# A change to a kernel

A Trainium2 kernel in Tile. Each change is traced through the code before it is run; then its result is given, and at the end why.

## The inputs

From the reference program:

~~~python
kernel_name = 'mk_flamingo_gated_d2_seqx_r4_b9a48d'
~~~

The reference program's inputs, by name, type and shape:

~~~text
x: float32 [16, 112, 256]
ctx_1024: float32 [16, 375, 256]
g_xattn: float32 [2]
g_ffn: float32 [2]
L0_xattn_Wq: float32 [16, 256, 16]
L0_xattn_bq: float32 [16, 16]
L0_xattn_Wk: float32 [16, 256, 16]
L0_xattn_bk: float32 [16, 16]
L0_xattn_Wv: float32 [16, 256, 16]
L0_xattn_bv: float32 [16, 16]
L0_xattn_Wo: float32 [256, 256]
L0_xattn_bo: float32 [256]
L0_ffn_router_w: float32 [256, 14]
L0_ffn_rms_w: float32 [14, 256]
L0_ffn_w1: float32 [14, 256, 512]
L0_ffn_w2: float32 [14, 512, 256]
L0_ffn_rms_w_s: float32 [2, 256]
L0_ffn_w1_s: float32 [2, 256, 512]
L0_ffn_w2_s: float32 [2, 512, 256]
L1_xattn_Wq: float32 [256, 256]
L1_xattn_bq: float32 [256]
L1_xattn_Wk: float32 [256, 256]
L1_xattn_bk: float32 [256]
L1_xattn_Wv: float32 [256, 256]
L1_xattn_bv: float32 [256]
L1_xattn_Wo: float32 [256, 256]
L1_xattn_bo: float32 [256]
L1_ffn_router_w: float32 [4, 256]
L1_ffn_rn_g: float32 [256]
L1_ffn_rn_b: float32 [256]
L1_ffn_w1: float32 [4, 256, 512]
L1_ffn_ln_g: float32 [4, 512]
L1_ffn_ln_b: float32 [4, 512]
L1_ffn_w2: float32 [4, 512, 256]
L1_ffn_on_g: float32 [256]
L1_ffn_on_b: float32 [256]
~~~

## The kernel

This version passes the check below. Parts that the changes do not touch are left out, as marked.

~~~python
from contextlib import ExitStack
import concourse.bass as bass
import concourse.tile as tile
from concourse import mybir
# ... lines 5 to 10 stand in the diff
PSUM = bass.MemoryType.PSUM
P = 128
B, TQ, S, D = 16, 112, 375, 256
KD = D // P
N = B * TQ
NT = N // P
SC = 125
NSC = S // SC
NH, HD = 16, 16
HP = 32
NQ = 4
ER, ES = 14, 2
# ... lines 23 to 28 stand in the diff
_n = 0
# ... lines 30 to 36 stand in the diff
    _n += _w
NCOLS = _n
NROWS = 4 * D + 4
@with_exitstack
# ... lines 41 to 47 stand in the diff
    keep = ctx.enter_context(tc.tile_pool(name="keep", bufs=1))
    wpool = ctx.enter_context(tc.tile_pool(name="wpool", bufs=3))
    work = ctx.enter_context(tc.tile_pool(name="work", bufs=3))
    def bc(ap, shape):
        return ap.unsqueeze(len(ap.shape)).to_broadcast(shape)
    def load(src, shape, name):
        t = const.tile(shape, F32, tag=name, name=name)
# ... lines 55 to 63 stand in the diff
        nc.scalar.dma_start(out=x_sb[:, i : i + 2, :], in_=x_t[:, i : i + 2, :])
    wv0_sb = load(wv0, [P, KD, D], "wv0")
# ... lines 66 to 73 stand in the diff
    wk1_sb = load(wk1, [P, KD, D], "wk1")
    wv1_sb = load(wv1, [P, KD, D], "wv1")
    wo1_sb = load(wo1, [P, KD, D], "wo1")
    def col(name, j=0, n=1):
        c = COLS[name] + j
        return cols_sb[:, c : c + n]
    ident = const.tile([P, P], F32, tag="ident", name="ident")
    make_identity(nc, ident)
    eps = const.tile([P, 2], F32, tag="eps", name="eps")
    nc.vector.memset(eps[:, 0:1], EPS)
    nc.vector.memset(eps[:, 1:2], RMS_EPS)
# ... lines 85 to 90 stand in the diff
    for j, g in enumerate((0, 1, 3, 3)):
        nc.vector.tensor_scalar(
            rowsg[:, j, :], rows_sb[:, j * D : (j + 1) * D], tg[:, g : g + 1], None, ALU.mult
        )
    def stats_of(mv, i, src):
        st = work.tile([P, 6], F32, tag="bnst", name="bnst")
        nc.vector.bn_stats(st, src)
        nc.vector.bn_aggr(mv[:, i, :], st)
    def small(name, w=NT):
        return work.tile([P, w], F32, tag=name, name=name, bufs=2)
    def rstd_of(mv):
        std, rstd = small("std"), small("rstd")
        nc.scalar.activation(std, mv[:, :, 1], AF.Sqrt, bias=eps[:, 0:1])
        nc.vector.reciprocal(rstd, std)
        return rstd
    def again(mv, rstd, which):
        ms, rt, inv = small("ms"), small("rt"), small("inv")
        nc.vector.tensor_mul(ms, rstd, rstd)
        nc.vector.tensor_mul(ms, ms, mv[:, :, 1])
# ... lines 110 to 121 stand in the diff
                )
                for k in range(KD):
                    nc.tensor.transpose(pt[:, k, j, :], xn[:, k * P : (k + 1) * P], ident)
            nc.scalar.copy(
# ... lines 126 to 137 stand in the diff
        nc.vector.tensor_reduce(sm, g, AX.X, ALU.add)
        nc.vector.reciprocal(sm, sm)
# ... lines 140 to 146 stand in the diff
            nc.vector.tensor_reduce(top, left, AX.X, ALU.max)
# ... lines 148 to 168 stand in the diff
        for i in range(NT):
            nc.gpsimd.tensor_add(x_sb[:, i, :], x_sb[:, i, :], rowsg[:, j, :])
    def out_proj(pool, tag, i, oT, wo_sb, g, mv):
        po = pool.tile([P, D], F32, tag=tag, name="po")
        for k in range(KD):
            nc.tensor.matmul(
                po, oT[:, k, i * P : (i + 1) * P], wo_sb[:, k, :],
                start=(k == 0), stop=(k == KD - 1),
            )
        nc.vector.scalar_tensor_tensor(
            x_sb[:, i, :], po, tg[:, g : g + 1], x_sb[:, i, :], ALU.mult, ALU.add
        )
        stats_of(mv, i, x_sb[:, i, :])
    blocks = [(t, min(4, NT - t)) for t in range(0, NT, 4)]
    mv0 = mv_tile("mv0")
    for i in range(NT):
        stats_of(mv0, i, x_sb[:, i, :])
    rstd0 = rstd_of(mv0)
    mv1 = mv_tile("mv1")
    with tc.tile_pool(name="a0", bufs=2) as a0, tc.tile_pool(
        name="a0_s", bufs=2, space=PSUM
    ) as ps_s, tc.tile_pool(name="a0_t", bufs=2, space=PSUM) as ps_t, tc.tile_pool(
        name="a0_mm", bufs=1, space=PSUM
    ) as ps_mm, tc.tile_pool(name="a0_o", bufs=1, space=PSUM) as ps_o:
        oT = keep.tile([P, KD, N], F32, tag="oT", name="oT0")
        xT = keep.tile([P, KD, N], F32, tag="xT", name="xT")
        vas = []
        for j in range(2):
            t = a0.tile([SC, NSC, NH, HP], F32, tag=f"va{j}", name=f"va{j}", bufs=1)
            nc.gpsimd.memset(t, 0.0)
            nc.gpsimd.memset(t[:, :, :, HD : HD + 1], 1.0)
            vas.append(t)
        bqs = a0.tile([P, NQ], F32, tag="bqs", name="bqs", bufs=1)
        nc.vector.tensor_scalar(bqs, col("bq0", 0, NQ), HD**-0.5, None, ALU.mult)
        G = 4
        kts, qts = {}, {}
        def bank(early):
            if early:
                return ps_s.tile([P, 2, 512], F32, tag="s", name="pearly")[:, 0, :]
            return ps_mm.tile([P, 512], F32, tag="mm", name="pmm")
        def keys(b, c, early=False):
            if c == 0:
                kts[b] = a0.tile([P, KD, S], F32, tag="kt", name="kt")
# ... lines 212 to 218 stand in the diff
        def values(b, s0, n, early=False):
            pv = bank(early)[:SC].rearrange("p (j d) -> p j d", d=D)
            for j in range(n):
# ... lines 222 to 228 stand in the diff
                nc.vector.tensor_copy(
                    vas[b % 2][:, s0 + j, :, 0:HD],
                    pv[:, j, :].rearrange("p (h k) -> p h k", k=HD),
                )
        def queries(b0, c, early=False):
            if c == 0:
                qts[b0 // G] = a0.tile([P, NQ, G * TQ], F32, tag="qt", name="qt")
            pq = bank(early)[:, : G * TQ]
            for k in range(KD):
                nc.tensor.matmul(
                    pq, wq0_sb[:, k, c * P : (c + 1) * P],
                    xT[:, k, b0 * TQ : (b0 + G) * TQ],
                    start=(k == 0), stop=(k == KD - 1),
                )
            nc.scalar.activation(
                qts[b0 // G][:, c, :], pq, AF.Identity, bias=bqs[:, c : c + 1], scale=HD**-0.5
            )
        def turned(i, early=False):
            pt = bank(early).rearrange("p (k j t) -> p k j t", k=KD, j=2)
            for j in range(2):
                xn = work.tile([P, D], F32, tag="xn", name="xn")
                nc.vector.tensor_scalar(
                    xn, x_sb[:, i + j, :], mv0[:, i + j, 0:1], rstd0[:, i + j : i + j + 1],
                    ALU.subtract, ALU.mult,
                )
                for k in range(KD):
                    nc.tensor.transpose(pt[:, k, j, :], xn[:, k * P : (k + 1) * P], ident)
                nc.gpsimd.tensor_add(x_sb[:, i + j, :], x_sb[:, i + j, :], rowsg[:, 0, :])
            nc.scalar.copy(
                xT[:, :, i * P : (i + 2) * P], pt.rearrange("p k j t -> p k (j t)")
            )
        def scores(b, c, j0):
            sp = ps_s.tile([P, 2, 512], F32, tag="s", name="sp")
            qt, kt = qts[b // G], kts[b]
            t0 = (b % G) * TQ
            for j in range(2):
                r = (j0 + j) * HP
                nc.tensor.matmul(
                    sp[:TQ, j, :S], qt[r : r + HP, c, t0 : t0 + TQ], kt[r : r + HP, c // 2, :],
# ... lines 268 to 270 left out
            nc.vector.tensor_reduce(mx, sp[:TQ, :, :S], AX.X, ALU.max, negate=True)
            p = a0.tile([TQ, 2, S], F32, tag="p", name="p", bufs=3)
            for j in range(2):
                nc.scalar.activation(p[:, j, :], sp[:TQ, j, :S], AF.Exp, bias=mx[:, j : j + 1])
            return p
        def turn(p):
            pT = a0.tile([SC, 2, NSC * TQ], F32, tag="pT", name="pT", bufs=3)
            for j in range(2):
                pp = ps_t.tile([SC, NSC * TQ], F32, tag="t", name="pp")
                for s in range(NSC):
                    nc.tensor.transpose(
                        pp[:, s * TQ : (s + 1) * TQ], p[:, j, s * SC : (s + 1) * SC],
                        ident[:TQ, :TQ],
# ... lines 284 to 300 left out
        def first_turn(b):
            pt = bank(False)[:TQ].rearrange("p (c m) -> p c m", m=P)
            for c in range(NQ):
                nc.tensor.transpose(pt[:, c, :], outs[b][:, c, :], ident)
            ph = pt.rearrange("p c (j k) -> p (c j) k", k=HP)
            rs = a0.tile([TQ, NH], F32, tag="rs", name="rs")
            nc.vector.reciprocal(rs, ph[:, :, HD])
            o = a0.tile([TQ, NH, HD], F32, tag="o", name="o")
            nc.vector.tensor_tensor(o, ph[:, :, 0:HD], bc(rs, [TQ, NH, HD]), ALU.mult)
            outs[b] = o.rearrange("p h k -> p (h k)")
        def second_turn(b):
            pt = bank(False)[:, : KD * TQ].rearrange("p (k t) -> p k t", k=KD)
            of = outs.pop(b)
            for k in range(KD):
                nc.tensor.transpose(pt[:, k, :], of[:, k * P : (k + 1) * P], ident[:TQ, :TQ])
            for k in range(KD):
                nc.scalar.activation(
                    oT[:, k, b * TQ : (b + 1) * TQ], pt[:, k, :], AF.Identity,
                    bias=col("bv0", k),
                )
        for c in range(KD):
            keys(0, c, True)
        values(0, 0, 2, True)
        values(0, 2, 1, True)
        for i in (0, 2):
            turned(i, True)
        for c in range(NQ):
            queries(0, c, True)
        pairs = [(b, c, j0) for b in range(B) for c in range(NQ) for j0 in (0, 2)]
        NP = NQ * 2
        side = {}
        def at(step, f, *args):
            side.setdefault(step, []).append((f, args))
        def project(i):
            out_proj(ps_mm, "mm", i, oT, wo0_sb, 0, mv1)
# ... lines 336 to 341 stand in the diff
                at(n0 + 4, values, b + 1, 0, 2)
                at(n0 + 5, values, b + 1, 2, 1)
            if b % G == G - 1 and b + 1 < B:
                for c in range(NQ):
                    at(n0 + 4 + c, queries, b + 1, c)
            if b in (0, 1, 3, 5, 6):
                at(n0 + 7 if b != 3 else n0 + 6, turned, {0: 4, 1: 6, 3: 8, 5: 10, 6: 12}[b])
            at(n0 + NP + 3, first_turn, b)
            at(n0 + NP + 5, second_turn, b)
            last_of[b] = n0 + NP + 5
        for i in range(NT):
            b = ((i + 1) * P - 1) // TQ
            at(last_of[b] + 2, project, i)
        turning, applying = None, None
        po = None
        for n in range(len(pairs) + max(side) - len(pairs) + 1):
            if n < len(pairs):
                p = scores(*pairs[n])
            turned_now = (turning[0], turn(turning[1])) if turning is not None else None
            for f, args in side.get(n, ()):
                f(*args)
            if applying is not None:
                b, c, j0 = applying[0]
                if c == 0 and j0 == 0:
                    po = ps_o.tile([P, NQ, TQ], F32, tag="av", name="po")
                apply(b, c, j0, applying[1], po)
                if c == NQ - 1 and j0 == 2:
                    outs[b] = a0.tile([P, NQ, TQ], F32, tag="oS", name="oS")
                    nc.vector.tensor_copy(outs[b], po)
            applying = turned_now
            turning = (pairs[n], p) if n < len(pairs) else None
    rstd1 = rstd_of(mv1)
    rt, inv = again(mv1, rstd1, 1)
    sc1 = small("sc1")
# ... lines 376 to 384 stand in the diff
                nc.tensor.matmul(
                    pr[:, i, :], xT[:, k, i * P : (i + 1) * P], router0_sb[:, k, :],
                    start=(k == 0), stop=(k == KD - 1),
# ... lines 388 to 408 stand in the diff
                for k in range(KD):
                    nc.tensor.matmul(
                        ph[:, : n * P], a[:, k, m * P : (m + 1) * P],
                        xT[:, k, t0 * P : (t0 + n) * P],
                        start=(k == 0), stop=(k == KD - 1),
# ... lines 414 to 420 stand in the diff
                for m in range(KH):
                    nc.tensor.matmul(
# ... lines 423 to 441 stand in the diff
        name="a1_mm", bufs=3, space=PSUM
    ) as ps_mm, tc.tile_pool(name="a1_s", bufs=2, space=PSUM) as ps_s, tc.tile_pool(
        name="a1_o", bufs=1, space=PSUM
    ) as ps_o:
        oT = keep.tile([P, KD, N], F32, tag="oT", name="oT1")
        def keys_values1(b):
            kt = a1.tile([P, KD, S], F32, tag="kt1", name="kt1")
            for c in range(KD):
# ... lines 450 to 456 stand in the diff
            v = a1.tile([SC, NSC, D], F32, tag="v1", name="v1", bufs=3)
            for s in range(NSC):
# ... lines 459 to 465 stand in the diff
            return kt, v
        G = 4
        def queries1(b0):
            qt = a1.tile([P, KD, G * TQ], F32, tag="qt1", name="qt1")
            for c in range(KD):
                pq = ps_mm.tile([P, G * TQ], F32, tag="mm", name="pq1")
                for k in range(KD):
                    nc.tensor.matmul(
                        pq, wq1_sb[:, k, c * P : (c + 1) * P],
                        xT[:, k, b0 * TQ : (b0 + G) * TQ],
                        start=(k == 0), stop=(k == KD - 1),
                    )
                nc.scalar.activation(qt[:, c, :], pq, AF.Identity, bias=col("bq1", c))
            return qt
        def scores1(b, qt, kt):
            ps = ps_s.tile([TQ, S], F32, tag="s", name="ps1")
            t0 = (b % G) * TQ
            for c in range(KD):
                nc.tensor.matmul(
                    ps, qt[:, c, t0 : t0 + TQ], kt[:, c, :],
                    start=(c == 0), stop=(c == KD - 1),
                )
            mx = a1.tile([TQ, 1], F32, tag="mx1", name="mx1")
            nc.vector.tensor_reduce(mx, ps, AX.X, ALU.max, negate=True)
            nc.vector.tensor_scalar(mx, mx, D**-0.5, None, ALU.mult)
            p = a1.tile([TQ, S], F32, tag="p1", name="p1")
            sm = a1.tile([TQ, 1], F32, tag="sm1", name="sm1")
            nc.scalar.activation(p, ps, AF.Exp, bias=mx, scale=D**-0.5, accum_out=sm)
            rs = a1.tile([TQ, 1], F32, tag="rs1", name="rs1")
            nc.vector.reciprocal(rs, sm)
            return p, rs
        def attend1(b, v, p, rs):
            ppT = ps_o.tile([SC, NSC, TQ], F32, tag="pT", name="ppT")
            for s in range(NSC):
                nc.tensor.transpose(ppT[:, s, :], p[:, s * SC : (s + 1) * SC], ident[:TQ, :TQ])
            pT = a1.tile([SC, NSC, TQ], F32, tag="pT1", name="pT1")
            nc.vector.tensor_copy(pT, ppT)
            pa = ps_o.tile([TQ, D], F32, tag="av", name="pa1")
            for s in range(NSC):
                nc.tensor.matmul(
                    pa, pT[:, s, :], v[:, s, :], start=(s == 0), stop=(s == NSC - 1)
                )
            att = a1.tile([TQ, D], F32, tag="att", name="att")
            nc.vector.tensor_scalar(att, pa, rs, None, ALU.mult)
            pt = ps_o.tile([P, KD, TQ], F32, tag="ot", name="pot1")
            for k in range(KD):
                nc.tensor.transpose(pt[:, k, :], att[:, k * P : (k + 1) * P], ident[:TQ, :TQ])
            for k in range(KD):
                cut = slice(b * TQ, (b + 1) * TQ)
# ... lines 515 to 520 stand in the diff
        done = 0
        prev = None
        for b in range(B + 1):
            if b < B:
                kt, v = pending
# ... lines 526 to 531 stand in the diff
                attend1(*prev)
            prev = cur
            while done < NT and (done + 1) * P <= b * TQ:
                out_proj(ps_mm, "mm", done, oT, wo1_sb, 1, mv3)
                done += 1
    rstd3 = rstd_of(mv3)
    _, inv3 = again(mv3, rstd3, 0)
    with tc.tile_pool(name="f1", bufs=2) as f1, tc.tile_pool(
        name="f1_h", bufs=3, space=PSUM
    ) as ps_h, tc.tile_pool(name="f1_t", bufs=3, space=PSUM) as ps_t, tc.tile_pool(
        name="f1_y", bufs=2, space=PSUM
    ) as ps_y:
        xT = transposed(ps_t, "t", mv3, rstd3)
        rg = f1.tile([P, KD, E1], F32, tag="rg", name="rg", bufs=1)
        rb = f1.tile([P, KD, P], F32, tag="rb", name="rb", bufs=1)
        for k in range(KD):
            nc.vector.tensor_scalar(rg[:, k, :], router1_sb[:, k, :], col("rn_g", k), None, ALU.mult)
            nc.vector.tensor_copy(rb[:, k, :], col("rn_b", k).to_broadcast([P, P]))
        pb = ps_h.tile([P, E1], F32, tag="h", name="pb")
        for k in range(KD):
            nc.tensor.matmul(
                pb, rb[:, k, :], router1_sb[:, k, :], start=(k == 0), stop=(k == KD - 1)
            )
        rbias = f1.tile([P, E1], F32, tag="rbias", name="rbias", bufs=1)
        nc.vector.tensor_copy(rbias, pb)
        pr = ps_y.tile([P, NT, E1], F32, tag="y", name="pr1")
        for i in range(NT):
            for k in range(KD):
                nc.tensor.matmul(
                    pr[:, i, :], xT[:, k, i * P : (i + 1) * P], rg[:, k, :],
                    start=(k == 0), stop=(k == KD - 1),
                )
        sh = [P, NT, E1]
# ... lines 565 to 571 stand in the diff
            for e in range(E1):
                a = wpool.tile([P, KD, HID], F32, tag="w1", name="w1b_sb")
                nc.sync.dma_start(out=a, in_=w1b[e].rearrange("(k p) h -> p k h", p=P))
                c = wpool.tile([P, KH, D], F32, tag="w2", name="w2b_sb")
                nc.sync.dma_start(out=c, in_=w2b[e].rearrange("(k p) d -> p k d", p=P))
                for t0, n in blocks:
                    yield e, a, c, t0, n
        def normed(e, a, c, t0, n):
            zs = []
            for j in range(n):
                i = t0 + j
                ph = ps_h.tile([P, HID], F32, tag="h", name="ph1")
                for k in range(KD):
                    nc.tensor.matmul(
                        ph, xT[:, k, i * P : (i + 1) * P], a[:, k, :],
                        start=(k == 0), stop=(k == KD - 1),
                    )
                mvh = f1.tile([P, 1, 2], F32, tag="mvh", name="mvh", bufs=4)
                stats_of(mvh, 0, ph)
                r = f1.tile([P, 1], F32, tag="rh", name="rh", bufs=4)
                nc.scalar.activation(r, mvh[:, 0, 1:2], AF.Sqrt, bias=eps[:, 0:1])
                nc.vector.reciprocal(r, r)
                z = f1.tile([P, HID], F32, tag="z", name="z", bufs=8)
                nc.vector.tensor_scalar(z, ph, mvh[:, 0, 0:1], r, ALU.subtract, ALU.mult)
                zs.append(z)
            return zs
        def output1(e, a, c, t0, n, zs):
            hT = f1.tile([P, KH, 4 * P], F32, tag="hT1", name="hT1")
            for m in range(KH):
                pt = ps_t.tile([P, 4 * P], F32, tag="t", name="ptz")
                for j in range(n):
                    nc.tensor.transpose(
                        pt[:, j * P : (j + 1) * P], zs[j][:, m * P : (m + 1) * P], ident
                    )
                nc.scalar.activation(
                    hT[:, m, : n * P], pt[:, : n * P], AF.Relu,
                    bias=col("ln_b", e * KH + m), scale=col("ln_g", e * KH + m),
                )
            for j in range(n):
                i = t0 + j
                py = ps_y.tile([P, D], F32, tag="y", name="py1")
                for m in range(KH):
                    nc.tensor.matmul(
                        py, hT[:, m, j * P : (j + 1) * P], c[:, m, :],
                        start=(m == 0), stop=(m == KH - 1),
                    )
                gate = gates1[:, i, e : e + 1]
                if e == 0:
                    nc.vector.tensor_scalar(acc[:, i, :], py, gate, None, ALU.mult)
                else:
                    nc.vector.scalar_tensor_tensor(
                        acc[:, i, :], py, gate, acc[:, i, :], ALU.mult, ALU.add
                    )
                if e == E1 - 1:
                    finish(i)
        def finish(i):
            stats_of(mv4, i, acc[:, i, :])
            r = f1.tile([P, 1], F32, tag="rh", name="rf", bufs=4)
            nc.scalar.activation(r, mv4[:, i, 1:2], AF.Sqrt, bias=eps[:, 0:1])
            nc.vector.reciprocal(r, r)
            y = f1.tile([P, D], F32, tag="yf", name="yf", bufs=3)
            nc.vector.tensor_scalar(y, acc[:, i, :], mv4[:, i, 0:1], r, ALU.subtract, ALU.mult)
            nc.gpsimd.tensor_mul(y, y, rowsg[:, 2, :])
            nc.gpsimd.tensor_add(y, y, x_sb[:, i, :])
            nc.sync.dma_start(out=out[i * P : (i + 1) * P, :], in_=y)
        prev = None
        first = True
        for unit in experts1():
            zs = normed(*unit)
            if first:
                add_bias_rows(3)
                first = False
            if prev is not None:
                output1(*prev)
            prev = (*unit, zs)
# ... lines 647 to 653 stand in the diff
    import concourse.bacc as bacc
    from concourse.bass_utils import run_bass_kernel_spmd
    a = {k: np.asarray(v) for k, v in inputs.items()}
    def split(w):
        return w.reshape(KD, P, -1).transpose(1, 0, 2)
    def heads(w):
        return w.transpose(1, 0, 2).reshape(D, NH * HD)
    def slots(w):
        z = np.zeros(w.shape[:-2] + (2, 2, 4, 2, HD), w.dtype)
        v = w.reshape(w.shape[:-2] + (2, 4, 2, HD))
        for u in range(2):
            z[..., u, :, u, :] = v[..., u, :]
        return z.reshape(w.shape[:-2] + (NQ * P,))
# ... lines 667 to 672 stand in the diff
    cols = np.concatenate(
        [
            columns(slots(a["L0_xattn_bq"]), NQ),
            columns(a["L0_xattn_bk"], KD),
            columns(by_slot(a["L0_xattn_bv"].reshape(D)), KD),
# ... lines 678 to 684 stand in the diff
            columns(a["L1_ffn_ln_g"], E1 * KH),
            columns(a["L1_ffn_ln_b"], E1 * KH),
        ],
        axis=1,
    )
    rows = np.concatenate(
        [
            a["L0_xattn_bo"], a["L1_xattn_bo"], a["L1_ffn_on_g"], a["L1_ffn_on_b"],
            a["g_xattn"], a["g_ffn"],
        ]
    )[None]
    laid = {
        "x": a["x"].reshape(N, D),
        "ctxT": a["ctx_1024"].reshape(B, S, KD, P).transpose(3, 0, 2, 1),
        "wq0": split(slots(q0)),
        "wk0": split(heads(a["L0_xattn_Wk"])),
        "wv0": split(heads(a["L0_xattn_Wv"])),
        "wo0": split(by_slot(a["L0_xattn_Wo"])),
        "wq1": split(a["L1_xattn_Wq"].T),
        "wk1": split(a["L1_xattn_Wk"].T),
        "wv1": split(a["L1_xattn_Wv"].T),
        "wo1": split(a["L1_xattn_Wo"].T),
        "cols": cols,
# ... lines 708 to 715 stand in the diff
        "w2b": a["L1_ffn_w2"],
    }
    nc = bacc.Bacc("TRN2", target_bir_lowering=False, num_devices=1)
    arrays, args = {}, []
    for name in _ARGS:
        v = np.ascontiguousarray(laid[name])
        arrays[f"in_{name}_dram"] = v
        args.append(
            nc.dram_tensor(
                f"in_{name}_dram", v.shape, mybir.dt.from_np(v.dtype), kind="ExternalInput"
            ).ap()
        )
    args.append(nc.dram_tensor("out_0_dram", (N, D), F32, kind="ExternalOutput").ap())
    with tile.TileContext(nc) as tc:
        tile_flamingo(tc, *args)
    r = run_bass_kernel_spmd(nc, [arrays], core_ids=[0])
    return r.results[0]["out_0_dram"].reshape(B, TQ, D)
~~~

## The check

Each version is built for the chip and then run in the instruction-level simulator with its race detector on. The run must end, and the outputs must be finite and agree with the reference within bounds. A version can fail by a data race, a semaphore race, a deadlock, NaN or inf, wrong values, a read of memory that it has not written, or a refusal by the build. The simulator fills memory that was never written with NaN and refuses most reads of bytes that still belong to an earlier tile. Tile gives a tile its slot at its first write; tiles of one tag take their slots in the order in which the code first writes them, while other ready work may be reordered; a deadlock over slots is found when the kernel is built. The race detector takes semaphore waits and drains, with what follows from them, as order. Queue order serves between TensorE's matmuls and transposes, except in the row-tile case below; on another engine it does not order a compute instruction's write after an earlier compute instruction's read, whatever the distance. It also counts as data races, when nothing orders them, two engines on one PSUM bank and 32-partition quadrant, reads included; two matmuls from different row tiles of one tiling mode into one bank and quadrant; and two Pool instructions in which different Q7 cores both read or both write the same 16 partitions, the cores being counted from each operand's start partition. A wait on an engine's compute instruction covers its earlier compute instructions. Most reads of SBUF or PSUM bytes last written under another tensor's name are refused, padding included.

## Change 1, to the kernel above

~~~diff
--- before.py
+++ after.py
@@ -5,6 +5,7 @@
 from concourse.masks import make_identity
 from concourse._compat import with_exitstack
 F32 = mybir.dt.float32
+I32 = mybir.dt.int32
 AF = mybir.ActivationFunctionType
 ALU = mybir.AluOpType
 AX = mybir.AxisListType
@@ -23,6 +24,8 @@
 HID = 512
 KH = HID // P
 E1 = 4
+TILES0 = 2 * NT + ER - 1
+WR = KD * HID + KH * D + KD
 EPS = 1e-5
 RMS_EPS = 1.1920929e-07
 COLS = {}
@@ -30,7 +33,7 @@
 for _name, _w in (
     ("bq0", NQ), ("bk0", KD), ("bv0", KD),
     ("bq1", KD), ("bk1", KD), ("bv1", KD),
-    ("rms", (ER + ES) * KD), ("rn_g", KD), ("rn_b", KD),
+    ("rms", ES * KD), ("rn_g", KD), ("rn_b", KD),
     ("ln_g", E1 * KH), ("ln_b", E1 * KH),
 ):
     COLS[_name] = _n
@@ -41,7 +44,7 @@
 def tile_flamingo(
     ctx: ExitStack, tc: tile.TileContext,
     x, ctxT, wq0, wk0, wv0, wo0, wq1, wk1, wv1, wo1, cols, rows,
-    router0, router1, w1, w2, w1s, w2s, w1b, w2b, out,
+    router0, router1, wr, w1s, w2s, w1b, w2b, out,
 ):
     nc = tc.nc
     const = ctx.enter_context(tc.tile_pool(name="const", bufs=1))
@@ -55,9 +58,13 @@
         nc.sync.dma_start(out=t, in_=src)
         return t
     x_sb = keep.tile([P, NT, D], F32, tag="x", name="x_sb")
-    ctx_sb = keep.tile([P, B, KD, S], F32, tag="ctx", name="ctx_sb")
     x_t = x.rearrange("(i p) d -> p i d", p=P)
-    nc.sync.dma_start(out=ctx_sb[:, 0], in_=ctxT[:, 0])
+    ctx_pool = ctx.enter_context(tc.tile_pool(name="ctxp", bufs=4))
+    ctxs = {}
+    def context(b):
+        ctxs[b] = ctx_pool.tile([P, KD, S], F32, tag="ctx", name="ctx_sb")
+        nc.sync.dma_start(out=ctxs[b], in_=ctxT[:, b])
+    context(0)
     wk0_sb = load(wk0, [P, KD, D], "wk0")
     cols_sb = load(cols, [P, NCOLS], "cols")
     for i in range(0, NT, 2):
@@ -66,8 +73,7 @@
     wq0_sb = load(wq0, [P, KD, NQ * P], "wq0")
     rows_sb = load(rows.to_broadcast([P, NROWS]), [P, NROWS], "rows")
     wo0_sb = load(wo0, [P, KD, D], "wo0")
-    for b in range(1, B):
-        nc.sync.dma_start(out=ctx_sb[:, b], in_=ctxT[:, b])
+    context(1)
     router0_sb = load(router0, [P, KD, ER], "router0")
     router1_sb = load(router1, [P, KD, E1], "router1")
     wq1_sb = load(wq1, [P, KD, D], "wq1")
@@ -85,6 +91,22 @@
     revi = const.tile([P, ER], F32, tag="revi", name="revi")
     for e in range(ER):
         nc.gpsimd.memset(revi[:, e : e + 1], float(ER - e))
+    ones = const.tile([P, P], F32, tag="ones", name="ones")
+    nc.gpsimd.memset(ones, 1.0)
+    below = const.tile([P, P], F32, tag="below", name="below")
+    nc.gpsimd.affine_select(
+        out=below, in_=ones, pattern=[[1, P]], compare_op=ALU.is_gt, fill=0.0, base=0,
+        channel_multiplier=-1,
+    )
+    marks_i = const.tile([P, 48], I32, tag="marks_i", name="marks_i")
+    nc.gpsimd.iota(marks_i, pattern=[[1, 48]], base=0, channel_multiplier=0)
+    marks = const.tile([P, 48], F32, tag="marks", name="marks")
+    nc.vector.tensor_copy(marks, marks_i)
+    full_marks = const.tile([P, NT], F32, tag="fmarks", name="full_marks")
+    nc.vector.tensor_scalar(full_marks, marks[:, :NT], float(P), None, ALU.mult)
+    dram = ctx.enter_context(tc.tile_pool(name="dram", bufs=1, space=bass.MemoryType.DRAM))
+    xg = dram.tile([TILES0 * P, D], F32, tag="xg", name="xg")
+    yg = dram.tile([TILES0 * P, D], F32, tag="yg", name="yg")
     tg = const.tile([P, 4], F32, tag="tg", name="tg")
     nc.scalar.activation(tg, rows_sb[:, 4 * D : 4 * D + 4], AF.Tanh)
     rowsg = const.tile([P, 4, D], F32, tag="rowsg", name="rowsg")
@@ -110,12 +132,15 @@
         nc.scalar.activation(rt, ms, AF.Sqrt, bias=eps[:, which : which + 1])
         nc.vector.reciprocal(inv, rt)
         return rt, inv
-    def transposed(pool, tag, mv, scale):
+    def transposed(pool, tag, mv, scale, kept=None):
         xT = keep.tile([P, KD, N], F32, tag="xT", name="xT")
         for i in range(0, NT, 2):
             pt = pool.tile([P, KD, 2, P], F32, tag=tag, name="ptx")
             for j in range(2):
-                xn = work.tile([P, D], F32, tag="xn", name="xn")
+                if kept is None:
+                    xn = work.tile([P, D], F32, tag="xn", name="xn")
+                else:
+                    xn = kept[:, i + j, :]
                 nc.vector.tensor_scalar(
                     xn, x_sb[:, i + j, :], mv[:, i + j, 0:1], scale[:, i + j : i + j + 1],
                     ALU.subtract, ALU.mult,
@@ -126,12 +151,12 @@
                 xT[:, :, i * P : (i + 2) * P], pt.rearrange("p k j t -> p k (j t)")
             )
         return xT
-    def top2_gates(logits, e, tiny, scale):
+    def top2(pool, logits, e, tiny, scale):
         sh = [P, NT, e]
         def full(name):
-            return work.tile(sh, F32, tag=f"{name}{e}", name=name, bufs=1)
+            return pool.tile(sh, F32, tag=f"{name}{e}", name=name, bufs=1)
         m, sm = small("m"), small("sm")
-        g, tmp, oh, ohs = full("g"), full("tmp"), full("oh"), full("ohs")
+        g, tmp = full("g"), full("tmp")
         nc.vector.tensor_reduce(m, logits, AX.X, ALU.max)
         nc.vector.tensor_tensor(g, logits, bc(m, sh), ALU.subtract)
         nc.scalar.activation(g, g, AF.Exp)
@@ -140,7 +165,7 @@
         nc.vector.tensor_tensor(g, g, bc(sm, sh), ALU.mult)
         left = g
         rev = revi[:, ER - e : ER].unsqueeze(1).to_broadcast(sh)
-        tops = []
+        tops, ohs = [], []
         for r in range(2):
             top, first = small(f"top{r}"), small(f"first{r}")
             tops.append(top)
@@ -148,21 +173,77 @@
             nc.vector.tensor_tensor(tmp, left, bc(top, sh), ALU.is_equal)
             nc.vector.tensor_tensor(tmp, tmp, rev, ALU.mult)
             nc.vector.tensor_reduce(first, tmp, AX.X, ALU.max)
-            dst = ohs if r == 0 else oh
-            nc.vector.tensor_tensor(dst, tmp, bc(first, sh), ALU.is_equal)
+            oh = full(f"oh{r}")
+            ohs.append(oh)
+            nc.vector.tensor_tensor(oh, tmp, bc(first, sh), ALU.is_equal)
             if r == 0:
                 left = full("left")
-                nc.vector.scalar_tensor_tensor(left, ohs, -2.0, g, ALU.mult, ALU.add)
-        nc.vector.tensor_add(ohs, ohs, oh)
+                nc.vector.scalar_tensor_tensor(left, oh, -2.0, g, ALU.mult, ALU.add)
         nc.vector.tensor_add(sm, tops[0], tops[1])
         nc.vector.tensor_scalar(sm, sm, tiny, None, ALU.add)
         nc.vector.reciprocal(sm, sm)
         if scale is not None:
             nc.vector.tensor_scalar(sm, sm, scale, None, ALU.mult)
-        gates = work.tile(sh, F32, tag=f"gates{e}", name="gates", bufs=1)
-        nc.vector.tensor_mul(gates, g, ohs)
-        nc.vector.tensor_tensor(gates, gates, bc(sm, sh), ALU.mult)
-        return gates
+        gates = pool.tile([P, NT, 2], F32, tag=f"gates{e}", name="gates", bufs=1)
+        for r in range(2):
+            nc.vector.tensor_mul(gates[:, :, r], tops[r], sm)
+        return ohs, gates
+    def places(wk, pool, tag, ohs, e, n):
+        sh = [P, NT, e]
+        def full(name, shape=sh, dtype=F32):
+            return wk.tile(shape, dtype, tag=f"{name}{e}", name=name, bufs=1)
+        both = full("both")
+        nc.vector.tensor_add(both, ohs[0], ohs[1])
+        flat = both.rearrange("p i e -> p (i e)")
+        ptot = pool.tile([P, NT, e], F32, tag=tag, name="ptot")
+        nc.tensor.matmul(ptot.rearrange("p i e -> p (i e)"), ones, flat, start=True, stop=True)
+        pin = pool.tile([P, NT, e], F32, tag=tag, name="pin")
+        nc.tensor.matmul(pin.rearrange("p i e -> p (i e)"), below, flat, start=True, stop=True)
+        run = full("run")
+        nc.vector.tensor_copy(run, ptot)
+        step = 1
+        while step < NT:
+            more = full(f"run{step}")
+            nc.vector.tensor_copy(more[:, :step, :], run[:, :step, :])
+            nc.vector.tensor_add(more[:, step:, :], run[:, step:, :], run[:, :-step, :])
+            run = more
+            step *= 2
+        fill = full("fill", [P, e, NT])
+        count = run[:, NT - 1, :]
+        nc.vector.tensor_tensor(
+            fill, bc(count, [P, e, NT]), full_marks.unsqueeze(1).to_broadcast([P, e, NT]), ALU.is_gt
+        )
+        own = full("own", [P, e])
+        nc.vector.tensor_reduce(own, fill, AX.X, ALU.add)
+        ends = own
+        step = 1
+        while step < e:
+            more = full(f"ends{step}", [P, e])
+            nc.vector.tensor_copy(more[:, :step], ends[:, :step])
+            nc.vector.tensor_add(more[:, step:], ends[:, step:], ends[:, :-step])
+            ends = more
+            step *= 2
+        past = full("past", [P, n, e])
+        nc.vector.tensor_tensor(
+            past, ends.unsqueeze(1).to_broadcast([P, n, e]), bc(marks[:, :n], [P, n, e]), ALU.is_le
+        )
+        owner = full("owner", [P, n])
+        nc.vector.tensor_reduce(owner, past, AX.X, ALU.add)
+        owner_i = full("owner_i", [P, n], I32)
+        nc.vector.tensor_scalar(owner_i, owner, float(e - 1), None, ALU.min)
+        base = full("base", [P, e])
+        nc.vector.tensor_sub(base, ends, own)
+        nc.vector.tensor_scalar(base, base, float(P), None, ALU.mult)
+        nc.vector.tensor_sub(run, run, ptot)
+        nc.vector.tensor_add(run, run, pin)
+        nc.vector.tensor_tensor(run, run, base.unsqueeze(1).to_broadcast(sh), ALU.add)
+        at = full("at", [P, NT, 2])
+        for r in range(2):
+            nc.vector.tensor_mul(both, ohs[r], run)
+            nc.vector.tensor_reduce(at[:, :, r], both, AX.X, ALU.add)
+        at_i = full("at_i", [P, NT, 2], I32)
+        nc.vector.tensor_copy(at_i, at)
+        return at_i, owner_i
     def mv_tile(name):
         return work.tile([P, NT, 2], F32, tag="mv", name=name, bufs=2)
     def add_bias_rows(j):
@@ -212,7 +293,7 @@
             pk = bank(early)[:, :S]
             for k in range(KD):
                 nc.tensor.matmul(
-                    pk, wk0_sb[:, k, c * P : (c + 1) * P], ctx_sb[:, b, k, :],
+                    pk, wk0_sb[:, k, c * P : (c + 1) * P], ctxs[b][:, k, :],
                     start=(k == 0), stop=(k == KD - 1),
                 )
             nc.scalar.activation(kts[b][:, c, :], pk, AF.Identity, bias=col("bk0", c))
@@ -222,7 +303,7 @@
                 s = s0 + j
                 for k in range(KD):
                     nc.tensor.matmul(
-                        pv[:, j, :], ctx_sb[:, b, k, s * SC : (s + 1) * SC], wv0_sb[:, k, :],
+                        pv[:, j, :], ctxs[b][:, k, s * SC : (s + 1) * SC], wv0_sb[:, k, :],
                         start=(k == 0), stop=(k == KD - 1),
                     )
             for j in range(n):
@@ -336,6 +417,8 @@
         last_of = {}
         for b in range(B):
             n0 = b * NP
+            if b + 2 < B:
+                at(n0, context, b + 2)
             if b + 1 < B:
                 at(n0 + 2, keys, b + 1, 0)
                 at(n0 + 3, keys, b + 1, 1)
@@ -376,9 +459,12 @@
     nc.vector.tensor_mul(sc1, rstd1, inv)
     mv2 = mv_tile("mv2")
     with tc.tile_pool(name="f0", bufs=3) as f0, tc.tile_pool(
-        name="f0_h", bufs=4, space=PSUM
-    ) as ps_h, tc.tile_pool(name="f0_y", bufs=4, space=PSUM) as ps_y:
-        xT = transposed(ps_y, "y", mv1, sc1)
+        name="f0_h", bufs=3, space=PSUM
+    ) as ps_h, tc.tile_pool(name="f0_y", bufs=3, space=PSUM) as ps_y, tc.tile_pool(
+        name="f0_x", bufs=2, space=PSUM
+    ) as ps_x:
+        xn_all = keep.tile([P, NT, D], F32, tag="oT", name="xn_all")
+        xT = transposed(ps_y, "y", mv1, sc1, xn_all)
         pr = ps_h.tile([P, NT, ER], F32, tag="h", name="pr")
         for i in range(NT):
             for k in range(KD):
@@ -388,21 +474,16 @@
                 )
         lg = f0.tile([P, NT, ER], F32, tag="lg", name="lg", bufs=1)
         nc.vector.tensor_tensor(lg, pr, bc(rt, [P, NT, ER]), ALU.mult)
-        gates = top2_gates(lg, ER, 1e-9, tg[:, 2:3])
-        def experts0():
-            for e in list(range(ER, ER + ES)) + list(range(ER)):
-                s1, s2 = (w1[e], w2[e]) if e < ER else (w1s[e - ER], w2s[e - ER])
-                a = wpool.tile([P, KD, HID], F32, tag="w1", name="w1_sb")
-                nc.sync.dma_start(out=a, in_=s1.rearrange("(k p) h -> p k h", p=P))
-                c = wpool.tile([P, KH, D], F32, tag="w2", name="w2_sb")
-                nc.sync.dma_start(out=c, in_=s2.rearrange("(k p) d -> p k d", p=P))
-                for k in range(KD):
-                    nc.gpsimd.tensor_scalar(
-                        a[:, k, :], a[:, k, :], col("rms", e * KD + k), None, ALU.mult
-                    )
-                for t0, n in blocks:
-                    yield e, a, c, t0, n
-        def hidden0(e, a, c, t0, n):
+        ohs, gates = top2(f0, lg, ER, 1e-9, tg[:, 2:3])
+        def shared_weights(e):
+            a = wpool.tile([P, KD, HID], F32, tag="w1", name="w1_sb")
+            nc.sync.dma_start(out=a, in_=w1s[e].rearrange("(k p) h -> p k h", p=P))
+            c = wpool.tile([P, KH, D], F32, tag="w2", name="w2_sb")
+            nc.sync.dma_start(out=c, in_=w2s[e].rearrange("(k p) d -> p k d", p=P))
+            for k in range(KD):
+                nc.gpsimd.tensor_scalar(a[:, k, :], a[:, k, :], col("rms", e * KD + k), None, ALU.mult)
+            return a, c
+        def hidden0(a, c, t0, n):
             hT = f0.tile([P, KH, 4 * P], F32, tag="hT", name="hT")
             for m in range(KH):
                 ph = ps_h.tile([P, 4 * P], F32, tag="h", name="ph")
@@ -414,7 +495,7 @@
                     )
                 nc.scalar.activation(hT[:, m, : n * P], ph[:, : n * P], AF.Silu)
             return hT
-        def output0(e, a, c, t0, n, hT):
+        def output0(a, c, t0, n, hT):
             for j in range(n):
                 i = t0 + j
                 py = ps_y.tile([P, D], F32, tag="y", name="py")
@@ -423,19 +504,95 @@
                         py, hT[:, m, j * P : (j + 1) * P], c[:, m, :],
                         start=(m == 0), stop=(m == KH - 1),
                     )
-                gate = gates[:, i, e : e + 1] if e < ER else tg[:, 2:3]
                 nc.vector.scalar_tensor_tensor(
-                    x_sb[:, i, :], py, gate, x_sb[:, i, :], ALU.mult, ALU.add
-                )
-                if e == ER - 1:
-                    stats_of(mv2, i, x_sb[:, i, :])
+                    x_sb[:, i, :], py, tg[:, 2:3], x_sb[:, i, :], ALU.mult, ALU.add
+                )
+        def routed_in(t):
+            w = f0.tile([P, WR], F32, tag="wr", name="wr_sb", bufs=4)
+            e = nc.values_load(
+                owner_i[0:1, t : t + 1], engines=[mybir.EngineType.SP], min_val=0, max_val=ER - 1
+            )
+            nc.sync.dma_start(out=w, in_=wr[bass.ds(e, 1)].rearrange("o p w -> p (o w)"))
+            g = f0.tile([P, D], F32, tag="xg", name="xg_sb")
+            nc.scalar.dma_start(out=g, in_=xg[t * P : (t + 1) * P, :])
+            px = ps_x.tile([P, KD, P], F32, tag="x", name="px")
+            xgT = f0.tile([P, KD, P], F32, tag="xgT", name="xgT")
+            for k in range(KD):
+                nc.tensor.transpose(px[:, k, :], g[:, k * P : (k + 1) * P], ident)
+            for k in range(KD):
+                nc.vector.tensor_scalar(
+                    xgT[:, k, :], px[:, k, :], w[:, WR - KD + k : WR - KD + k + 1], None, ALU.mult
+                )
+            return w, xgT
+        def routed_hidden(w, xgT):
+            a = w[:, : KD * HID].rearrange("p (k h) -> p k h", k=KD)
+            ph = ps_h.tile([P, KH, P], F32, tag="h", name="phr")
+            for m in range(KH):
+                for k in range(KD):
+                    nc.tensor.matmul(
+                        ph[:, m, :], a[:, k, m * P : (m + 1) * P], xgT[:, k, :],
+                        start=(k == 0), stop=(k == KD - 1),
+                    )
+            hT = f0.tile([P, KH, P], F32, tag="hTr", name="hTr")
+            nc.scalar.activation(hT, ph, AF.Silu)
+            return hT
+        def routed_out(t, w, hT):
+            c = w[:, KD * HID : KD * HID + KH * D].rearrange("p (k d) -> p k d", k=KH)
+            py = ps_y.tile([P, D], F32, tag="y", name="pyr")
+            for m in range(KH):
+                nc.tensor.matmul(py, hT[:, m, :], c[:, m, :], start=(m == 0), stop=(m == KH - 1))
+            y = f0.tile([P, D], F32, tag="yr", name="yr")
+            nc.vector.tensor_copy(y, py)
+            nc.sync.dma_start(out=yg[t * P : (t + 1) * P, :], in_=y)
+        units = []
+        for e in range(ES):
+            a, c = shared_weights(e)
+            units += [(a, c, t0, n) for t0, n in blocks]
+        first, rest = units[: len(blocks) + 1], units[len(blocks) + 1 :]
         prev = None
-        for unit in experts0():
+        for n, unit in enumerate(first):
+            hT = hidden0(*unit)
+            if n == 0:
+                at_i, owner_i = places(f0, ps_x, "x", ohs, ER, TILES0)
+                for i in range(NT):
+                    for r in range(2):
+                        nc.gpsimd.indirect_dma_start(
+                            out=xg, out_offset=bass.IndirectOffsetOnAxis(ap=at_i[:, i, r : r + 1], axis=0),
+                            in_=xn_all[:, i, :], in_offset=None,
+                        )
+            if prev is not None:
+                output0(*prev)
+            prev = (*unit, hT)
+        output0(*prev)
+        ready = routed_in(0)
+        prev = None
+        for t in range(TILES0):
+            w, xgT = ready
+            if t + 1 < TILES0:
+                ready = routed_in(t + 1)
+            hT = routed_hidden(w, xgT)
+            if prev is not None:
+                routed_out(*prev)
+            prev = (t, w, hT)
+        routed_out(*prev)
+        prev = None
+        for unit in rest:
             hT = hidden0(*unit)
             if prev is not None:
                 output0(*prev)
             prev = (*unit, hT)
         output0(*prev)
+        for i in range(NT):
+            for r in range(2):
+                y = f0.tile([P, D], F32, tag="yb", name="yb", bufs=4)
+                nc.gpsimd.indirect_dma_start(
+                    out=y, out_offset=None, in_=yg,
+                    in_offset=bass.IndirectOffsetOnAxis(ap=at_i[:, i, r : r + 1], axis=0),
+                )
+                nc.vector.scalar_tensor_tensor(
+                    x_sb[:, i, :], y, gates[:, i, r : r + 1], x_sb[:, i, :], ALU.mult, ALU.add
+                )
+            stats_of(mv2, i, x_sb[:, i, :])
     rstd2 = rstd_of(mv2)
     mv3 = mv_tile("mv3")
     with tc.tile_pool(name="a1", bufs=2) as a1, tc.tile_pool(
@@ -450,7 +607,7 @@
                 pk = ps_mm.tile([P, S], F32, tag="mm", name="pk1")
                 for k in range(KD):
                     nc.tensor.matmul(
-                        pk, wk1_sb[:, k, c * P : (c + 1) * P], ctx_sb[:, b, k, :],
+                        pk, wk1_sb[:, k, c * P : (c + 1) * P], ctxs[b][:, k, :],
                         start=(k == 0), stop=(k == KD - 1),
                     )
                 nc.scalar.activation(kt[:, c, :], pk, AF.Identity, bias=col("bk1", c))
@@ -459,7 +616,7 @@
                 pv = ps_mm.tile([SC, D], F32, tag="mm", name="pv1")
                 for k in range(KD):
                     nc.tensor.matmul(
-                        pv, ctx_sb[:, b, k, s * SC : (s + 1) * SC], wv1_sb[:, k, :],
+                        pv, ctxs[b][:, k, s * SC : (s + 1) * SC], wv1_sb[:, k, :],
                         start=(k == 0), stop=(k == KD - 1),
                     )
                 nc.vector.tensor_copy(v[:, s, :], pv)
@@ -515,6 +672,8 @@
                 nc.vector.scalar_tensor_tensor(
                     oT[:, k, cut], pt[:, k, :], col("bv1", k), xT[:, k, cut], ALU.add, ALU.add
                 )
+        context(0)
+        context(1)
         pending = keys_values1(0)
         xT = transposed(ps_mm, "mm", mv2, rstd2)
         add_bias_rows(1)
@@ -526,6 +685,8 @@
                 if b % G == 0:
                     qt = queries1(b)
                 cur = (b, v, *scores1(b, qt, kt))
+            if b + 2 < B:
+                context(b + 2)
             if b + 1 < B:
                 pending = keys_values1(b + 1)
             if prev is not None:
@@ -565,7 +726,12 @@
         lg = f1.tile(sh, F32, tag="lg1", name="lg1", bufs=1)
         nc.vector.tensor_tensor(lg, pr, bc(inv3, sh), ALU.mult)
         nc.vector.tensor_tensor(lg, lg, rbias.unsqueeze(1).to_broadcast(sh), ALU.add)
-        gates1 = top2_gates(lg, E1, 1e-8, None)
+        ohs, tops = top2(f1, lg, E1, 1e-8, None)
+        gates1 = f1.tile(sh, F32, tag="gates1", name="gates1", bufs=1)
+        more1 = f1.tile(sh, F32, tag="more1", name="more1", bufs=1)
+        nc.vector.tensor_tensor(gates1, ohs[0], bc(tops[:, :, 0], sh), ALU.mult)
+        nc.vector.tensor_tensor(more1, ohs[1], bc(tops[:, :, 1], sh), ALU.mult)
+        nc.vector.tensor_add(gates1, gates1, more1)
         acc = f1.tile([P, NT, D], F32, tag="acc", name="acc", bufs=1)
         mv4 = mv_tile("mv4")
         def experts1():
@@ -647,7 +813,7 @@
         output1(*prev)
 _ARGS = [
     "x", "ctxT", "wq0", "wk0", "wv0", "wo0", "wq1", "wk1", "wv1", "wo1", "cols", "rows",
-    "router0", "router1", "w1", "w2", "w1s", "w2s", "w1b", "w2b",
+    "router0", "router1", "wr", "w1s", "w2s", "w1b", "w2b",
 ]
 def kernel(**inputs):
     import numpy as np
@@ -667,6 +833,8 @@
     def by_slot(w):
         v = w.reshape((2, 4, 2, HD) + w.shape[1:])
         return v.swapaxes(1, 2).reshape(w.shape)
+    def rows_of(w):
+        return w.reshape(w.shape[0], -1, P, w.shape[2]).transpose(0, 2, 1, 3).reshape(w.shape[0], P, -1)
     def columns(v, w):
         return v.reshape(w, P).T
     q0 = a["L0_xattn_Wq"].transpose(1, 0, 2)
@@ -678,7 +846,6 @@
             columns(a["L1_xattn_bq"], KD),
             columns(a["L1_xattn_bk"], KD),
             columns(a["L1_xattn_bv"], KD),
-            columns(a["L0_ffn_rms_w"], ER * KD),
             columns(a["L0_ffn_rms_w_s"], ES * KD),
             columns(a["L1_ffn_rn_g"], KD),
             columns(a["L1_ffn_rn_b"], KD),
@@ -708,8 +875,10 @@
         "rows": rows,
         "router0": split(a["L0_ffn_router_w"]),
         "router1": split(a["L1_ffn_router_w"].T),
-        "w1": a["L0_ffn_w1"],
-        "w2": a["L0_ffn_w2"],
+        "wr": np.concatenate(
+            [rows_of(a["L0_ffn_w1"]), rows_of(a["L0_ffn_w2"]), rows_of(a["L0_ffn_rms_w"][..., None])],
+            axis=2,
+        ),
         "w1s": a["L0_ffn_w1_s"],
         "w2s": a["L0_ffn_w2_s"],
         "w1b": a["L1_ffn_w1"],
~~~

### Trace

1. Hunks in order.
 - Constants: I32; TILES0 = 2·14+14−1 = 41; WR = 1024+1024+2 = 2050; "rms" columns shrink to ES·KD.
 - Arguments: `wr` replaces `w1, w2`.
 - Context: `ctx_sb` becomes pool `ctxp`, tag "ctx", four slots of [P,2,375], refilled by `context(b)`.
 - Constants: `ones`, `below`, `marks_i`, `marks`, `full_marks`; DRAM tiles `xg`, `yg` of [5248,256].
 - `transposed` gains `kept`; `top2` returns two one-hots and two gates; `places` makes `at_i` and `owner_i`.
 - keys/values use `ctxs[b]`; the pair loop schedules `context(b + 2)`.
 - f0: PSUM tags "h" 3, "y" 3, "x" 2; `xn_all` under keep tag "oT"; dense routed experts become scatter, 41 tiles, gather.
 - a1: context reloads. f1: gates rebuilt from `ohs` and `tops`. Host: `rows_of` and `wr`.

2. Does the context ring starve or overwrite? Layer 0 writes 0 and 1 first, then `at(n0, context, b + 2)`. At b=0 context 2 arrives, while keys 1 run at n0+2. At b=2, context 4 takes slot 0, whose last reader was `values(0, 2, 1, True)`, traced before the loop. At b=13, context 15 is loaded; b=14 and 15 schedule none. Layer 1 calls `context(0)` and `context(1)` before `keys_values1(0)`, then b+2 ahead of `pending = keys_values1(b + 1)`. Each dictionary entry is written before its readers, and each slot's old readers come earlier in the code. No cycle arises.

3. Does SBUF hold f0? Rounding each tile up to 32 bytes:
 - const: weights 18432, rows 4128, rowsg 4096, cols 224, ident/ones/below 1536, the remaining small tiles 736, total 29152.
 - keep: 3·14336 = 43008. wpool: 24576. ctxp: 4·3008 = 12032. work: about 4960.
 - f0: hT 24576, wr 4·8224 = 32896, xg/xgT/hTr/yr/yb 19456, `lg` and top2 about 4928, places about 8928, total about 90784.
 The sum is about 204512 against about 208 KiB. About 8 KiB remain, so space does not refuse it.

4. PSUM: 3+3+2 = 8 banks. `phr` is [P,4,128] fp32, 2048 bytes, exactly one bank. Its four groups run one after another, each k=0 start and k=1 stop before the next m, so no open partial sum loses its bits. `ptot` and `pin` are 784 bytes each in two "x" slots; both are last read in `places`, before `px` needs them.

5. Is the `oT` reuse sound? `xn_all` is 14·256·4 = 14336 bytes, as is `oT0`. The projections that read `oT0` precede it, and `oT1` is written only in a1, after the scatters read `xn_all`. Tile's release covers both ends, so lifetimes do not overlap.

6. Are the operands of the new constants legal? GpSimd memset, affine_select and iota all act on SBUF. `pattern=[[1, P]]` with multiplier −1 and is_gt keeps m−p > 0, so `below[p,m]`=1 for p<m. As lhsT it gives the count over earlier partitions, which is the exclusive prefix wanted. The VectorE instructions on PSUM in `places` have one PSUM operand each: `tensor_copy(run, ptot)`, `tensor_sub(run, run, ptot)` and `tensor_add(run, run, pin)`.

7. Are row numbers right? The scan uses steps 1, 2, 4, 8, fresh tags each, and ends inclusive over 14 tiles. `fill` counts j with count > 128j, which is ceil(count/128). `ends` is its inclusive scan. `base` = (ends−own)·128. `run − ptot + pin + base` is zero-based. If counts are 130 and 256, own = 2, 2; ends = 2, 4; expert 1 starts at row 256. `owner` for t=0,1 is 0, and for t=2,3 is 1; tail tiles are clamped to 13 by `float(e - 1)`. The sum of ceilings is at most 28+13 = 41. Indices stay in bounds and unique, as the DMA page of the Trainium skill demands of a scatter.

8. Who writes the bytes that `routed_in` reads? The only writer of `xg` is `nc.gpsimd.indirect_dma_start(out=xg, ...)`, run 14·2 times with 128 rows each: 3584 rows. The reader is `nc.scalar.dma_start(out=g, in_=xg[t * P : (t + 1) * P, :])` for t = 0..40: 5248 rows. Thus 5248−3584 = 1664 rows are read without a writer. Is there a zero fill of `xg`? Between its `dram.tile` line and the scatters no line writes it. The shortfall does not depend on routing: unique rows can never cover more than 3584.

9. Could those reads be harmless? Row t of `g` becomes column t of `px`; if the transpose moves data without arithmetic, NaN stays in that column, then goes through `xgT`, `phr`, Silu, `pyr`, and into unused rows of `yg`. The gather with `at_i` skips them, so the final output might be finite. Yet never-written memory is filled with NaN, and the padding is genuinely loaded and computed with. The DMA into `g` is the first touch. In a partly filled expert tile this occurs early; with t=40 the tile is generally all padding.

10. Ordering of scatter and load: both name the DRAM tile `xg`, and Tile tracks that history, so the SP and ACT readers wait for the completion of all scatters. `yg` is written by 41 stores and all gathers follow. No race appears there.

11. Remaining places. `wr` concatenates w1 as [E,P,KD·HID], w2 as [E,P,KH·D] and rms as the last KD columns; the slice `WR - KD + k` matches. `values_load` bounds 0..13 match the clamp. Gates carry `tops[r]·sm` with tanh folded in; layer 1 recombines the one-hots correctly. Units: both shared weights fit in three slots; five units run first, three afterwards. `stats_of(mv2...)` follows both gathers.

12. Weighing: space, banks, ring and index arithmetic hold. The certain fault is the 1664 unwritten rows of `xg` loaded by `routed_in`. The forecast is a refusal as a read of never-written memory; NaN reported on the way is the close alternative, and a pass remains possible only if padding in DRAM is tolerated.

Verdict before the run: it reads memory that it has not written, or goes out of bounds (chance of passing: 22 in 100).

### Result

The version produced NaN or inf.

~~~text
NonfiniteError: xg_141 has 17152 nan elements, 52.34375%
~~~

## Trying a fix

Steps 8 and 9 found this: the tile of `xg` that `routed_in` loads is 32768 elements, [128,256], and 17152 of them are 67 rows that no scatter reached, leaving 61 written. All 5248 rows need a finite value before the 28 scatters.

~~~diff
--- before.py
+++ after.py
@@ -108,4 +108,8 @@
     xg = dram.tile([TILES0 * P, D], F32, tag="xg", name="xg")
     yg = dram.tile([TILES0 * P, D], F32, tag="yg", name="yg")
+    zeros = const.tile([P, D], F32, tag="zeros", name="zeros")
+    nc.gpsimd.memset(zeros, 0.0)
+    for t in range(TILES0):
+        nc.sync.dma_start(out=xg[t * P : (t + 1) * P, :], in_=zeros)
     tg = const.tile([P, 4], F32, tag="tg", name="tg")
     nc.scalar.activation(tg, rows_sb[:, 4 * D : 4 * D + 4], AF.Tanh)
~~~

The 41 stores cover all 5248 rows of `xg`, and Tile makes each scatter wait for them because both name that tile. Padding rows become zero, and Silu of zero keeps them finite in `yg`. The new constant costs 1024 of about 8 KiB left in SBUF. The remaining risk is a fault later in the kernel that the stop at this load hid: the register-indexed weight load, the gathers or layer 1. That is moderate. Chance of passing: 80 in 100.

The patched version passed the check.

The run confirms that the filled `xg` passes the whole check, so the later faults that the forecast feared did not show; the patched version was not run on a chip. The patch cures the fault, and the sparse routing stays whole. It gives up 1024 bytes per partition and writes 3584 of the rows twice, and the scatters must wait for the 41 stores. The fill could also stand in f0, just before `places`.

## Why change 1 failed

Steps 8 and 9 and the try give the cause. The deciding rule is the check's own: memory that was never written holds NaN, and a padding row counts as soon as a DMA loads it, whether or not `at_i` ever gathers it.

Before the change these lines had no such rows. The dense experts read `xT`, which `transposed` wrote for every token, and nothing passed through a DRAM tile.

On a chip (not run) the padding would be leftover DRAM data. After the transpose each row stays in its own column, and the gathers through `at_i` skip padding rows, so finite leftovers do no harm. Whether a leftover NaN crosses to real rows depends on the fp32 transpose, `out = in.T @ identity` on the Trainium skill's page "TensorE: Matmul & The Clock Gate". Harm is therefore unclear.

The trace in hindsight. Step 8 decided the case, and its numbers recount correctly. Step 12 ranked the reported form second: its "a refusal as a read of never-written memory" is false, since a `NonfiniteError` on NaN came, which the step held as "the close alternative". Step 10's "the SP and ACT readers wait" is false for `xg`: its only reader is `nc.scalar.dma_start`, on ACT. Step 9's hope that NaN could stay in skipped rows rested on a guess about the transpose; the result shows that NaN in a partly filled tile is already reported, so padding that is never gathered does not save the version. The space sum of step 3 recounts to 204512, and the patched version, with 1024 bytes more, was built.

To carry over. When dense work becomes scatter, fixed-size tiles and gather, compare the rows the scatters write with the rows the tile loads read; under this check, padding that a load reads needs a writer even if its results are never gathered.
